# Softmax normalisation on the Pool engine: a negated masked weight replaces the subtracted product, and the drain moves to the diagonal step

A Trainium2 kernel in raw Bass, reviewed for correctness before it was run.

## The reference

~~~python
import numpy as np
import jax
import jax.numpy as jnp
def _softmax(x, axis=-1):
    return jax.nn.softmax(x, axis=axis)
def _gelu(x):
    return jax.nn.gelu(x, approximate=True)
def _silu(x):
    return jax.nn.silu(x)
def _sigmoid(x):
    return jax.nn.sigmoid(x)
def _layernorm(x, axis=-1, eps=1e-05):
    m = jnp.mean(x, axis=axis, keepdims=True)
    v = jnp.var(x, axis=axis, keepdims=True)
    return (x - m) / jnp.sqrt(v + eps)
def _scatter_add(tgt, idx, src, axis=0):
    return tgt.at[idx].add(src)
def _segment_sum(src, seg, n):
    return jax.ops.segment_sum(src, seg, n)
kernel_name = 'mk_sandwich_d1_jaxref_r4_e9ebc0'
def setup_inputs(seed: int=0):
    np.random.seed(seed)
    _w = jnp.asarray
    def _L0_attn_setup():
        import jax, jax.numpy as jnp
        import numpy as np
        B, S, HIDDEN = (2, 512, 1024)
        TP = 2
        PART = HIDDEN // TP
        NUM_HEADS = 16 // TP
        HEAD_DIM = PART // NUM_HEADS
        MASKED_BIAS = -10000.0
        key = jax.random.key(seed)
        k_x, k_wq, k_bq, k_wo, k_bo = jax.random.split(key, 5)
        x = jax.random.normal(k_x, (B, S, HIDDEN), dtype=jnp.float32)
        w_qkv = jax.random.normal(k_wq, (3 * PART, HIDDEN), dtype=jnp.float32) * 0.02
        b_qkv = jax.random.normal(k_bq, (3 * PART,), dtype=jnp.float32) * 0.02
        w_o = jax.random.normal(k_wo, (HIDDEN, PART), dtype=jnp.float32) * 0.02
        b_o = jax.random.normal(k_bo, (HIDDEN,), dtype=jnp.float32) * 0.02
        return {'x': x, 'w_qkv': w_qkv, 'b_qkv': b_qkv, 'w_o': w_o, 'b_o': b_o}
    _L0_attn_in = _L0_attn_setup()
    def _L0_ffn_setup():
        import jax, jax.numpy as jnp
        import numpy as np
        RANKS = (8, 16, 32, 64)
        TOPK = 1
        SCALING = 1.0 / 4
        key = jax.random.key(seed)
        ks = jax.random.split(key, 7)
        D_IN, D_OUT, MAX_R, N_RANKS = (1024, 1024, 64, len(RANKS))
        B_, S_ = (4, 512)
        return {'hidden_states': jax.random.normal(ks[0], (B_, S_, D_IN), jnp.float32), 'W': jax.random.normal(ks[1], (D_OUT, D_IN), jnp.float32) * 0.02, 'b': jax.random.normal(ks[2], (D_OUT,), jnp.float32) * 0.02, 'A': jax.random.normal(ks[3], (MAX_R, D_IN), jnp.float32) * 0.02, 'B': jnp.zeros((D_OUT, MAX_R), jnp.float32) + jax.random.normal(ks[4], (D_OUT, MAX_R), jnp.float32) * 0.02, 'gate_w': jax.random.normal(ks[5], (N_RANKS, D_IN), jnp.float32) * 0.02, 'gate_b': jax.random.normal(ks[6], (N_RANKS,), jnp.float32) * 0.02}
    _L0_ffn_in = _L0_ffn_setup()
    _d = {'L0_attn_x': _L0_attn_in['x'], 'L0_attn_w_qkv': _L0_attn_in['w_qkv'], 'L0_attn_b_qkv': _L0_attn_in['b_qkv'], 'L0_attn_w_o': _L0_attn_in['w_o'], 'L0_attn_b_o': _L0_attn_in['b_o'], 'L0_ffn_W': _L0_ffn_in['W'], 'L0_ffn_b': _L0_ffn_in['b'], 'L0_ffn_A': _L0_ffn_in['A'], 'L0_ffn_B': _L0_ffn_in['B'], 'L0_ffn_gate_w': _L0_ffn_in['gate_w'], 'L0_ffn_gate_b': _L0_ffn_in['gate_b']}
    _x0 = _d['L0_attn_x']
    _d['L0_attn_x'] = jax.random.normal(jax.random.fold_in(jax.random.key(seed), 1), (8, 512, 1024), dtype=_x0.dtype)
    del _x0
    return _d
def reference(L0_attn_x, L0_attn_w_qkv, L0_attn_b_qkv, L0_attn_w_o, L0_attn_b_o, L0_ffn_W, L0_ffn_b, L0_ffn_A, L0_ffn_B, L0_ffn_gate_w, L0_ffn_gate_b):
    def _L0_attn_ref(x, w_qkv, b_qkv, w_o, b_o):
        import jax, jax.numpy as jnp
        import numpy as np
        B, S, HIDDEN = (2, 512, 1024)
        TP = 2
        PART = HIDDEN // TP
        NUM_HEADS = 16 // TP
        HEAD_DIM = PART // NUM_HEADS
        MASKED_BIAS = -10000.0
        b, s, _ = x.shape
        qkv = x @ w_qkv.T + b_qkv
        q, k, v = jnp.split(qkv, 3, axis=-1)
        def to_heads(a):
            return a.reshape(b, s, NUM_HEADS, HEAD_DIM).transpose(0, 2, 1, 3)
        q, k, v = (to_heads(q), to_heads(k), to_heads(v))
        scores = jnp.einsum('bhfc,bhtc->bhft', k, q)
        causal = jnp.triu(jnp.ones((s, s), dtype=bool))
        scores = jnp.where(causal[None, None], scores, MASKED_BIAS)
        attn = jax.nn.softmax(scores, axis=-2)
        vals = jnp.einsum('bhft,bhfc->bhtc', attn, v)
        vals = vals.transpose(0, 2, 1, 3).reshape(b, s, PART)
        out = vals @ w_o.T + b_o
        return out
    def _L0_ffn_ref(hidden_states, W, b, A, B, gate_w, gate_b):
        import jax, jax.numpy as jnp
        import numpy as np
        RANKS = (8, 16, 32, 64)
        TOPK = 1
        SCALING = 1.0 / 4
        bsz, seq, d_in = hidden_states.shape
        out = jnp.einsum('bsd,od->bso', hidden_states, W) + b
        x = hidden_states.reshape(-1, d_in)
        scores = x @ gate_w.T + gate_b
        probs = jax.nn.softmax(scores, axis=-1)
        routing_weights, selected = jax.lax.top_k(probs, TOPK)
        routing_weights = routing_weights / jnp.sum(routing_weights, axis=-1, keepdims=True)
        lora_outputs = jnp.stack([x @ A[:r, :].T @ B[:, :r].T for r in RANKS], axis=1)
        sel = jnp.take_along_axis(lora_outputs, selected[:, :, None], axis=1)
        final = jnp.sum(sel * routing_weights[:, :, None], axis=1)
        return out + final.reshape(bsz, seq, -1)
    x = L0_attn_x
    x = x + _layernorm(_L0_attn_ref(_layernorm(x, axis=-1), L0_attn_w_qkv, L0_attn_b_qkv, L0_attn_w_o, L0_attn_b_o), axis=-1)
    x = x + _layernorm(_L0_ffn_ref(_layernorm(x, axis=-1), L0_ffn_W, L0_ffn_b, L0_ffn_A, L0_ffn_B, L0_ffn_gate_w, L0_ffn_gate_b), axis=-1)
    return x
_drawn_inputs = setup_inputs
def setup_inputs(seed=0):
    import zlib
    import numpy as np
    out = dict(_drawn_inputs(seed))
    spreads = {}
    factors = {'L0_ffn_b': 3.238, 'L0_ffn_gate_b': 22.242}
    for name, (base, spread) in spreads.items():
        noise = np.random.default_rng([zlib.crc32(name.encode()), seed]).standard_normal(out[name].shape)
        drawn = base * np.exp(spread * noise) if base else spread * noise
        out[name] = jnp.asarray(drawn.astype(out[name].dtype))
    for name, factor in factors.items():
        out[name] = (out[name] * factor).astype(out[name].dtype)
    return out
~~~

## The kernel before

This version passed the check below.

Parts that the change does not touch are left out, as marked.

~~~python
from collections import namedtuple
from contextlib import ExitStack
import concourse.bass as bass
from concourse import mybir
ALU = mybir.AluOpType
ACT = mybir.ActivationFunctionType
AX = mybir.AxisListType
F32 = mybir.dt.float32
F32R = mybir.dt.float32r
U32 = mybir.dt.uint32
P = 128
EPS = 1e-5
MASKED = -10000.0
Programs = namedtuple("Programs", "sync gpsimd vector scalar tensor last_transposes last_values last_low", defaults=(None,) * 3)
class Constants:
    def __init__(self, nc, ctx, NG, S):
        def sb(name, shape, dt):
            return ctx.enter_context(nc.sbuf_tensor(name, shape, dt))
        self.ident = sb("ident", [P, P], F32)
        self.mhalf = sb("mhalf", [P, 1], F32)
        self.eps = sb("eps", [P, 1], F32)
        self.keep = sb("keep", [P, NG], F32)
        self.vt = sb("vt", [P, S], F32)
class Output:
    AHEAD = 4
    def __init__(self, nc, ctx, whole, S, D, PART, R, NAG):
        def sb(name, shape, dt, c=ctx):
            return c.enter_context(nc.sbuf_tensor(name, shape, dt))
        def sem(name):
            return whole.enter_context(nc.semaphore(name))
        KD, KV = D // P, PART // P
# ... lines 32 to 96 left out
def attention_phase(nc, whole, x, wqkvT, bqk, bv, valsT, wl_late, vals_stored, ps_o, C, W, woT, bo, wagT, BT, gb):
    NB, S, D = x.shape
    E = wqkvT.shape[1]
    PART = E // 3
    HD = 64
    NH = PART // HD
    NPAIR = NH // 2
    KD = D // P
    NT = S // P
    assert NT == 4 and NH == 8 and S == 512
    PT_OFF = [0, 512, 896, 1152]
    PT_N = 1280
    PT_GROUP = [(0, 512), (512, 512), (1024, 256)]
    PT_BLOCKS = [(i, j, PT_OFF[j] + (i - j) * P) for j in range(NT) for i in range(j, NT)]
    S_OFF = {3: 0, 2: 512, 0: 896, 1: 1024}
    LOW_AT, DIAGONAL_AT, ROOM = 10, 20, 26
    WHOLE, FIRST, SECOND = range(KD), range(KD // 2), range(KD // 2, KD)
    BETWEEN = [
# ... lines 115 to 125 left out
    BETWEEN_LAST = [
# ... lines 127 to 132 left out
    TURNED = {2: [(0, 0), None, (0, 1)], 3: [(1, 0), (1, 1), (2, 0)], 4: [(2, 1), (3, 0), (3, 1)]}
    X_SLOT = 5
    BARE = 6
    AHEAD = (1, 2, 3, 6, 7)
    BEHIND = 4
    LATE_EXPS = (BEHIND, BARE + 1)
    SOON = (0, 1, 5)
    SLOTS = len(BETWEEN)
    KEPT = KD - 2
    with ExitStack() as ctx:
        def sb(name, shape, dt, c=ctx):
            return c.enter_context(nc.sbuf_tensor(name, shape, dt))
        def sem(name):
            return whole.enter_context(nc.semaphore(name))
        wh_v = sb("wh_v", [P, KD, PART], F32R)
        wl_v = sb("wl_v", [P, KEPT, PART], F32R)
        with ExitStack() as shared:
            x3 = sb("x3", [P, 2, PART], F32, shared)
        wl_v_late = sb("wl_v_late", [P, KD - KEPT, PART], F32R)
        xs = sb("xs", [P, 3, D], F32)
        wh = sb("wh", [P, KD, 2 * PART], F32R)
        wl = sb("wl", [P, KD, 2 * PART], F32R)
        xTh = sb("xTh", [P, KD, S], F32R)
        xTl = sb("xTl", [P, KD, S], F32R)
        kst, qst = [], []
        for i in range(2):
            kst.append(sb(f"kst{i}", [P, 2, 2, S], F32R))
            qst.append(sb(f"qst{i}", [P, 2, S], F32R))
        RAW = 5
        with ExitStack() as early:
            raw = sb("raw", [P, RAW, 2 * PART], F32, early)
        v = sb("v", [P, NT, NH, 2 * HD], F32R)
        PT = sb("PT", [P, ROOM * P], F32R)
        totals = sb("totals", [P, NH, 2 * HD], F32R)
        vsum = sb("vsum", [P, PART], F32)
        vsum_h = sb("vsum_h", [P, PART], F32R)
        vsum_l = sb("vsum_l", [P, PART], F32R)
        ones = sb("ones", [P, 2], F32R)
        pr = sb("pr", [P, 2, PT_N], F32)
        maskf = sb("maskf", [P, P], F32)
        masked = sb("masked", [P, 1], F32)
        cnt = sb("cnt", [P, 4], F32)
        bqk_s = sb("bqk_s", [P, 2 * NPAIR], F32)
        bv_s = sb("bv_s", [HD, NH], F32)
        stats = sb("stats", [P, NT, 12], F32)
        mv = sb("mv", [P, NT, 2], F32)
        var_eps = sb("var_eps", [P, NT], F32)
        rstd = sb("rstd", [P, NT], F32)
        nmean = sb("nmean", [P, NT], F32)
        shift0 = sb("shift0", [P, 1], F32)
        mone = sb("mone", [P, 1], F32)
        hold = sb("hold", [1, 15], F32)
        nm = sb("nm", [P, 2, 4], F32)
        acc = sb("acc", [P, 2, 4], F32)
        wm = sb("wm", [P, 2, 4], F32)
        cw = sb("cw", [P, 2, 4], F32)
        den = sb("den", [P, 2, 4], F32)
        rden = sb("rden", [P, 2, 4], F32)
        wn = sb("wn", [P, 2, 4], F32R)
        ps_s = ctx.enter_context(nc.psum_tensor("ps_s", [P, 3 * 512], F32))
        ps_j = [ps_o[:, i, :] for i in range(2)]
        ps_t = [ctx.enter_context(nc.psum_tensor(f"ps_t{i}", [P, 512], F32)) for i in range(2)]
        ps_v = ctx.enter_context(nc.psum_tensor("ps_v", [P, 512], F32))
        x_landed = [sem(f"x_landed{i}") for i in range(NT)]
        w_landed = [sem(f"w_landed{i}") for i in range(RAW)]
        bias_landed = sem("bias_landed")
        consts = sem("consts")
        w_hi = sem("w_hi")
        w0_lo = sem("w0_lo")
        w_ready = sem("w_ready")
        mv_ready = sem("mv_ready")
        ve_done = sem("ve_done")
        x0_shift = sem("x0_shift")
        x0_first = sem("x0_first")
        xn_ready = sem("xn_ready")
        t_full = [sem(f"t_full{i}") for i in range(2)]
        t_hi = sem("t_hi")
        t_lo = sem("t_lo")
        x0_full = sem("x0_full")
        x0_hi = sem("x0_hi")
        x0_lo = sem("x0_lo")
        x_full = sem("x_full")
        x_raw = sem("x_raw")
        x_read = sem("x_read")
        x_hi_act = sem("x_hi_act")
        x_hi_pool = sem("x_hi_pool")
        x_lo_dve = sem("x_lo_dve")
        x_lo_pool = sem("x_lo_pool")
        wl_back = sem("wl_back")
        k_full = sem("k_full")
        k_high = sem("k_high")
        k_low = sem("k_low")
        q_full = sem("q_full")
        q_high = sem("q_high")
        q_low = sem("q_low")
        v_full = sem("v_full")
        v_high = sem("v_high")
        v_low = sem("v_low")
        vsum_ready = sem("vsum_ready")
        vsum_high = sem("vsum_high")
        vsum_low = sem("vsum_low")
        totals_full = sem("totals_full")
        totals_high = sem("totals_high")
        totals_low = sem("totals_low")
        k_dup = [sem(f"k_dup{i}") for i in range(2)]
        s_done = sem("s_done")
        held = sem("held")
        mask_done = sem("mask_done")
        max_done = sem("max_done")
        nm_ready = sem("nm_ready")
        exp_done = sem("exp_done")
        cw_done = sem("cw_done")
# ... lines 245 to 254 left out
        HIGH_ROWS = [PT[:, PT_OFF[j]:PT_OFF[j] + (NT - j) * P] for j in range(NT)]
        LOW_ROWS = [PT[:, LOW_AT * P + PT_OFF[j]:LOW_AT * P + PT_OFF[j] + (NT - j) * P] for j in range(NT)]
        HIGH_GROUPS = [PT[:, o:o + n] for o, n in PT_GROUP]
        LOW_GROUPS = [PT[:, LOW_AT * P + o:LOW_AT * P + o + n] for o, n in PT_GROUP]
        DIAGONALS = [PT[:, (DIAGONAL_AT + 3 * q) * P:(DIAGONAL_AT + 3 * q + 3) * P] for q in range(2)]
# ... lines 260 to 262 left out
        W_CHUNKS = [[k] for k in range(KD)] + [[k, k + 1] for k in range(0, KD, 2)]
# ... lines 264 to 292 left out
        X_BANK = {(0, 0): 1, (0, 1): 1, (1, 0): 0, (1, 1): 0, (2, 1): 1, (3, 0): 1, (3, 1): 1}
# ... lines 294 to 373 left out
                store_vals(4, b)
                sp.wait_ge(W.x1_done, 4)
                sp.dma_start(W.xs[0][:, :], xf[P:2 * P, :]).then_inc(W.x_landed[0], 16)
                sp.wait_ge(W.v_ready, 3)
                load_vals(4)
                for h in (5, 6, 7):
                    store_vals(h, b)
            def load_w(n):
                if n == RAW:
                    sp.wait_ge(w0_lo, 1)
                elif n > RAW:
                    sp.wait_ge(w_ready, n - RAW)
                ks = W_CHUNKS[n]
                if len(ks) == 1:
                    source = wqkvT[ks[0] * P:(ks[0] + 1) * P, 0:2 * PART]
                else:
                    source = wqkvT[ks[0] * P:(ks[0] + 2) * P, 2 * PART:3 * PART].rearrange("(k p) c -> p k c", p=P)
                sp.dma_start(raw_chunk(n), source).then_inc(w_landed[n % RAW], 16)
            for t in range(3):
                load_x(t, 0)
            load_x(3, 0)
            for n in range(3):
                load_w(n)
            sp.dma_start(bqk_s[:, :], bqk).then_inc(bias_landed, 16)
            sp.dma_start(bv_s[:, :], bv).then_inc(bias_landed, 16)
            for n in range(3, len(W_CHUNKS)):
                load_w(n)
            dup_k(0, 0)
            sp.wait_ge(w_ready, len(W_CHUNKS) - 1)
            sp.dma_start(wl_late[:, :, :], wl_v_late[:, :, :].bitcast(F32)).then_inc(wl_back, 16)
            dup_k(1, 0)
            with sp.Fori(0, NB - 1) as b:
                body(b)
            last_body(NB - 1)
        def gpsimd(pool):
            def layernorm(t, b):
                n, q = 4 * b + t, t
                pool.wait_ge(mv_ready, n + 1)
                pool.tensor_tensor(var_eps[:, q:q + 1], mv[:, q, 1:2], eps[:, :], ALU.add).then_inc(ve_done, 1)
                pool.tensor_tensor(nmean[:, q:q + 1], mv[:, q, 0:1], mone[:, :], ALU.mult)
                pool.wait_ge(ve_done, n + 1)
                pool.tensor_tensor(rstd[:, q:q + 1], var_eps[:, q:q + 1], mhalf[:, :], ALU.pow)
                pool.drain()
                if isinstance(b, int) and n == 0:
                    pool.tensor_tensor(shift0[:, :], nmean[:, q:q + 1], rstd[:, q:q + 1], ALU.mult).then_inc(x0_shift, 1)
                    return
                at = x_tile(t, b)
                pool.tensor_scalar(at, at, nmean[:, q:q + 1], rstd[:, q:q + 1], ALU.add, ALU.mult)\
                    .then_inc(xn_ready, 1)
            def denominator(h, b):
                H, q = 8 * b + h, h % 2
                pool.wait_ge(exp_done, H + 1)
                pool.tensor_tensor(cw[:, q, :], wm[:, q, :], cnt[:, :], ALU.mult).then_inc(cw_done, 1)
                pool.wait_ge(cw_done, H + 1)
                pool.tensor_tensor(den[:, q, :], cw[:, q, :], acc[:, q, :], ALU.add).then_inc(den_ready, 1)
            def weights(h, b):
                H, q = 8 * b + h, h % 2
                pool.wait_ge(rden_ready, H + 1)
                pool.tensor_tensor(wn[:, q, :], wm[:, q, :], rden[:, q, :], ALU.mult)
            def diagonal(h, b):
                H, q = 8 * b + h, h % 2
                pool.wait_ge(pv_done, H + 1)
                pool.tensor_tensor(DIAGONALS[q].rearrange("p (i t) -> p i t", i=3),
                                   ident[:, :].unsqueeze(1).to_broadcast([P, 3, P]),
                                   wn[:, q, 0:3].bitcast(F32).unsqueeze(2).to_broadcast([P, 3, P]), ALU.mult)\
                    .then_inc(d_ready, 1)
            def normalise(h, b):
                H, q = 8 * b + h, h % 2
                pool.drain()
                for i in range(NT):
                    at = pr[:, q, S_OFF[i]:S_OFF[i] + (i + 1) * P]
                    last = pool.tensor_scalar(at, at, rden[:, q, i:i + 1], wn[:, q, i:i + 1].bitcast(F32),
                                              ALU.mult, ALU.subtract)
                last.then_inc(p_ready, 1)
            def split_x(g, b, tiles):
                for t in tiles:
                    if g == 0 or t == 1:
                        pool.wait_ge(x_hi_act, 6 * b + 4 * g + t - 5)
                    else:
                        pool.wait_ge(q_full, 4 * b)
                        pool.wait_ge(x_raw, 8 * b - 6 + 2 * t)
                        pool.tensor_tensor(hold[:, 1 + t:2 + t], mone[0:1, :], mone[0:1, :], ALU.mult)
                        pool.tensor_scalar(x_place(xTh, t, g), x_turned(t, b, g), 1.0, 1.0, ALU.mult, ALU.mult)\
                            .then_inc(x_hi_pool, 1)
                        pool.wait_ge(x_hi_pool, 2 * b + t - 3)
                    pool.tensor_tensor(x_place(xTl, t, g), x_turned(t, b, g), x_place(xTh, t, g).bitcast(F32),
                                       ALU.subtract).then_inc(x_lo_pool, 1)
            def body(b):
                for h in range(NH):
                    if h == X_SLOT:
                        split_x(0, b + 1, (0, 1))
                        split_x(1, b + 1, (2, 3))
                    denominator(h, b)
                    if h == X_SLOT:
                        split_x(1, b + 1, (1,))
                    weights(h, b)
                    normalise(h, b)
                    if h < 4:
                        layernorm(h, b + 1)
                    diagonal(h, b)
            def next_low(n):
                _, _, raw_place, hi, lo = W.chunks[n]
                pool.wait_ge(next_hi, n + 1)
                pool.tensor_tensor(lo, raw_place, hi.bitcast(F32), ALU.subtract).then_inc(next_lo_pool, 1)
            def tile_scale(c, row, n):
                pool.wait_ge(W.mv_ready[c], n + 1)
                pool.tensor_tensor(W.var_eps[row], W.mv[row][:, 1:2], eps[:, :], ALU.add)
                pool.drain()
                pool.tensor_tensor(W.rstd[row], W.var_eps[row], mhalf[:, :], ALU.pow)
                pool.drain()
                pool.tensor_scalar(W.shift[row], W.mv[row][:, 0:1], W.rstd[row], -1.0, ALU.mult, ALU.mult)\
                    .then_inc(W.ln_ready[c], 1)
            def tile_residual(n):
                pool.wait_ge(W.x_landed[0], 16 * (n + 1))
                for half in range(2):
                    pool.wait_ge(W.z_done, 2 + 2 * n + half + 1)
                    cols = slice(PART * half, PART * half + PART)
                    pool.tensor_tensor(W.x1[n][:, cols], W.xs[0][:, cols], W.z[:, cols], ALU.add).then_inc(W.x1_done, 1)
            def last_body(b):
                turns = ((W.z_done, 2), (W.zf_done, 2), (W.out_done, 2), (W.x2_full, 2), (W.x1_done, 2),
                         (W.out_stored[0], 16), (W.out_stored[1], 16), (W.f_done, 3))
                for at, (done, turn) in enumerate(turns):
                    pool.memset(hold[:, 5 + at:6 + at], 0.0).then_inc(done, turn)
                for h in range(NH):
                    if h >= 5:
                        if h == 6:
                            tile_scale(0, 0, 0)
                        pool.wait_ge(nm_ready, 8 * b + h + 1)
# ... lines 502 to 519 left out
            pool.memset(mhalf[:, :], -0.5).then_inc(consts, 1)
            pool.memset(mone[:, :], -1.0).then_inc(consts, 1)
            pool.memset(eps[:, :], EPS).then_inc(consts, 1)
            pool.memset(C.keep[:, :], 1.0).then_inc(consts, 1)
            pool.memset(masked[:, :], MASKED).then_inc(consts, 1)
            for i in range(NT):
                pool.memset(cnt[:, i:i + 1], float(S - (i + 1) * P)).then_inc(consts, 1)
            pool.memset(wm[:, :, :], 0.0).then_inc(consts, 1)
            pool.memset(ones[:, :].bitcast(F32), 1.0).then_inc(consts, 1)
            pool.memset(hold[:, 1:2], 0.0).then_inc(vals_ready, 1)
# ... lines 530 to 540 left out
            pool.wait_ge(w_hi, 1)
            pool.tensor_tensor(wl_chunk(0), raw_chunk(0), wh_chunk(0).bitcast(F32), ALU.subtract).then_inc(w0_lo, 1)
            with pool.Fori(0, NB - 1) as b:
                body(b)
            last_body(NB - 1)
        def vector(dve):
            def layernorm_stats(t, b):
# ... lines 548 to 551 left out
                for i in range(2):
                    dve.bn_stats(stats[:, q, 6 * i:6 * i + 6], x_half(t, b, i))
                dve.drain()
                dve.bn_aggr(mv[:, q, :], stats[:, q, :]).then_inc(mv_ready, 1)
            def x0_low(t):
                for g in range(2):
                    dve.wait_ge(x0_hi, 2 * t + g + 1)
                    dve.tensor_tensor(x_place(xTl, t, g), x0_bank(t, g)[:, :].rearrange("p (k t) -> p k t", k=4),
                                      x_place(xTh, t, g).bitcast(F32), ALU.subtract).then_inc(x_lo_dve, 1)
            def x_back(t, g, b):
                dve.wait_ge(x_full, 8 * b - 7 + 2 * t + g)
                dve.tensor_copy(x_half(t, b, g), x_bank(t, g)[:, :]).then_inc(x_raw, 1)
            def x_low(g, b):
                for t in ((2, 3) if g == 0 else (0,)):
                    dve.wait_ge(x_hi_act, 6 * b + 4 * g + t - 5)
                    dve.tensor_tensor(x_place(xTl, t, g), x_turned(t, b, g), x_place(xTh, t, g).bitcast(F32),
                                      ALU.subtract).then_inc(x_lo_dve, 1)
            def p_lo(h, g, b):
                n = PT_GROUP[g][1] // P
                dve.wait_ge(t_hi, 3 * (8 * b + h) + g + 1)
                dve.tensor_tensor(LOW_GROUPS[g].rearrange("p (n c) -> p n c", n=n),
                                  ps_t[g % 2][:, 0:n * P].rearrange("p (n c) -> p n c", n=n),
                                  HIGH_GROUPS[g].bitcast(F32), ALU.subtract).then_inc(t_lo, 1)
            def q_lo(p, b):
                dve.wait_ge(q_high, 4 * b + p + 1)
                for s in range(2):
                    own, other = (slice(0, HD), slice(HD, P)) if s == 0 else (slice(HD, P), slice(0, HD))
                    last = dve.scalar_tensor_tensor(
                        out=qst[p % 2][other, s, :], in0=q_bank(p, b)[own, :], scalar=bqk_s[own, p:p + 1],
                        in1=qst[p % 2][own, s, :].bitcast(F32), op0=ALU.add, op1=ALU.subtract)
                last.then_inc(q_low, 1)
            def k_lo(p, b):
                dve.wait_ge(k_high, 4 * b + p + 1)
                for s in range(2):
                    own = slice(0, HD) if s == 0 else slice(HD, P)
                    last = dve.scalar_tensor_tensor(
                        out=kst[p % 2][own, s, 1, :], in0=k_bank(p, b)[own, :],
                        scalar=bqk_s[own, NPAIR + p:NPAIR + p + 1],
                        in1=kst[p % 2][own, s, 0, :].bitcast(F32), op0=ALU.add, op1=ALU.subtract)
                last.then_inc(k_low, 1)
            def v_lo(t, b):
                dve.wait_ge(v_high, 4 * b + t + 1)
                if t > 0:
                    dve.wait_ge(v_low, 4 * b + t)
                    done = dve.tensor_tensor(vsum[:, :], ps_j[t % 2][:, :], vsum[:, :], ALU.add)
                    if t == NT - 1:
                        done.then_inc(vsum_ready, 1)
                dve.tensor_tensor(v[:, t, :, HD:2 * HD], ps_j[t % 2][:, :].rearrange("p (h c) -> p h c", h=NH),
                                  v[:, t, :, 0:HD].bitcast(F32), ALU.subtract).then_inc(v_low, 1)
            def vsum_lo(b):
                dve.wait_ge(vsum_high, b + 1)
                dve.tensor_tensor(vsum_l[:, :], vsum[:, :], vsum_h[:, :].bitcast(F32), ALU.subtract).then_inc(vsum_low, 1)
            def totals_lo(b):
                dve.wait_ge(totals_high, b + 1)
                dve.tensor_tensor(totals[:, :, HD:2 * HD], ps_t[1][:, :].rearrange("p (h c) -> p h c", h=NH),
                                  totals[:, :, 0:HD].bitcast(F32), ALU.subtract).then_inc(totals_low, 1)
            def scores_max(h, b):
                H, q = 8 * b + h, h % 2
# ... lines 610 to 613 left out
                diag = ps_s[:, 384:1536].rearrange("p (i c) -> p i c", c=384)[:, :, 0:P]
                dve.copy_predicated(diag, m.unsqueeze(1).to_broadcast([P, 3, P]),
                                    masked[:, :].unsqueeze(1).to_broadcast([P, 3, P])).then_inc(mask_done, 1)
                dve.copy_predicated(ps_s[:, 896:1024], m, masked[:, :].to_broadcast([P, P])).then_inc(mask_done, 1)
                dve.wait_ge(mask_done, 2 * H + 2)
                for i in range(NT):
# ... lines 620 to 624 left out
            def reciprocal(h, b):
                dve.wait_ge(den_ready, 8 * b + h + 1)
                dve.reciprocal(rden[:, h % 2, :], den[:, h % 2, :]).then_inc(rden_ready, 1)
            def vals_sum(h, b):
                H = 8 * b + h
                dve.wait_ge(vlo_done, H + 1)
                dve.wait_ge(vals_stored, 16 + 16 * H)
                dve.scalar_tensor_tensor(out=vt[0:HD, :], in0=ps_v[0:HD, :], scalar=bv_s[:, h:h + 1],
                                         in1=vt[HD:P, :], op0=ALU.add, op1=ALU.add).then_inc(vals_ready, 1)
            def next_low(n):
                _, _, raw_place, hi, lo = W.chunks[n]
                dve.wait_ge(next_hi, n + 1)
                dve.tensor_tensor(lo, raw_place, hi.bitcast(F32), ALU.subtract).then_inc(next_lo, 1)
            def tile_vals_low(n):
                dve.wait_ge(W.v_hi, n + 1)
                dve.tensor_tensor(W.vl[:, n % 2, :, :], W.vraw[:, n % 2, :, :], W.vh[:, n % 2, :, :].bitcast(F32),
                                  ALU.subtract).then_inc(W.v_ready, 1)
            def tile_out(n, half, statistics=True):
                cols = slice(PART * half, PART * half + PART)
                if n == 0 and half == 0:
                    dve.wait_ge(W.bo_landed, 16)
                dve.wait_ge(W.o_full, 2 * n + half + 1)
                dve.tensor_tensor(W.y[n][:, cols], ps_j[half][:, :], W.bo_s[:, cols], ALU.add).then_inc(W.y_done, 1)
                if not statistics:
                    return
                dve.drain()
                dve.bn_stats(W.stats[0][:, 6 * half:6 * half + 6], W.y[n][:, cols])
                if half == 1:
                    dve.drain()
                    dve.bn_aggr(W.mv[n], W.stats[0]).then_inc(W.mv_ready[0], 1)
            def tile_statistics(n):
                for half in range(2):
                    dve.wait_ge(W.x1_done, 2 + 2 * n + half + 1)
                    dve.bn_stats(W.stats[1][:, 6 * half:6 * half + 6], W.x1[n][:, PART * half:PART * half + PART])
                dve.drain()
                dve.bn_aggr(W.mv[4], W.stats[1]).then_inc(W.mv_ready[1], 1)
            def product_statistics(n):
                for half in range(2):
                    dve.bn_stats(W.stats[0][:, 6 * half:6 * half + 6], W.y[n][:, PART * half:PART * half + PART])
                dve.drain()
                dve.bn_aggr(W.mv[n], W.stats[0]).then_inc(W.mv_ready[0], 1)
            def tile_low():
                for g in range(2):
                    dve.wait_ge(W.x2_hi, g + 1)
                    dve.tensor_tensor(W.x2Tl[0][:, 4 * g:4 * g + 4, :],
                                      ps_s[:, 512 * g:512 * g + 512].rearrange("p (k t) -> p k t", k=4),
                                      W.x2Th[0][:, 4 * g:4 * g + 4, :].bitcast(F32), ALU.subtract).then_inc(W.x2_lo, 1)
            def lows(h, part, b):
                for kind, p, row, ks in between(BETWEEN, h, part, b):
# ... lines 674 to 798 left out
            def split_w(n):
                dve.wait_ge(w_hi, n + 1)
                dve.tensor_tensor(wl_chunk(n), raw_chunk(n), wh_chunk(n).bitcast(F32), ALU.subtract)\
                    .then_inc(w_ready, 1)
            for t in range(3):
# ... lines 804 to 820 left out
        def scalar(act):
# ... lines 822 to 874 left out
            def exps(h, b):
                H, q = 8 * b + h, h % 2
                act.wait_ge(nm_ready, H + 1)
                act.activation(wm[:, q, 0:3], nm[:, q, 0:3], ACT.Exp, bias=masked[:, :])
                for i in range(NT):
                    n = (i + 1) * P
# ... lines 881 to 883 left out
            def vals_lo_part(h, b):
                H = 8 * b + h
# ... lines 886 to 1054 left out
        def last_low(dve):
            _, _, raw_place, hi, lo = W.chunks[W.B]
            dve.wait_ge(next_hi, W.B + 1)
            dve.tensor_tensor(lo, raw_place, hi.bitcast(F32), ALU.subtract).then_inc(next_lo, 1)
        def values(pe, h, b):
            H = 8 * b + h
# ... lines 1061 to 1073 left out
        def value_totals(pe, b):
            pe.wait_ge(vsum_low, b + 1)
            pe.wait_ge(t_lo, 3 * 8 * b + 2)
            for part in (vsum_h, vsum_l):
                last = pe.matmul(ps_t[1][:, :], ones[:, 0:1].to_broadcast([P, P]), part[:, :],
                                 start=(part is vsum_h), stop=(part is vsum_l))
            last.then_inc(totals_full, 1)
        def transpose_p(pe, h, g, b):
            H = 8 * b + h
# ... lines 1083 to 1088 left out
            o, n = PT_GROUP[g]
            for i, j, at in PT_BLOCKS:
                if o <= at < o + n:
                    last = pe.transpose(ps_t[g % 2][:, at - o:at - o + P],
                                        pr[:, h % 2, S_OFF[i] + j * P:S_OFF[i] + (j + 1) * P], ident[:, :])
            last.then_inc(t_full[g % 2], 1)
# ... lines 1095 to 1332 left out
def output_phase(nc, whole, x, valsT, vals_stored, ps_o, C, W, bf, out):
    NB, S, D = x.shape
    PART = valsT.shape[1]
    R = W.R
    RANKS = (8, 16, 32, 64)
    NG = len(RANKS)
    NAG = W.wagh.shape[2]
    GW = NAG // 3
# ... lines 1341 to 1343 left out
    BANK_COLS = [(0, GW), (GW, 2 * GW), (2 * GW, D)]
    BANK_ORDER = (2, 0, 1)
    KD = D // P
    KV = PART // P
    H = 512
    LAST_PIECES = [(0, H), (H, H + H // 2), (H + H // 2, D)]
    with ExitStack() as ctx:
        def sb(name, shape, dt, c=ctx):
            return c.enter_context(nc.sbuf_tensor(name, shape, dt))
        def sem(name):
            return whole.enter_context(nc.semaphore(name))
# ... lines 1355 to 1375 left out
        ps_f = ctx.enter_context(nc.psum_tensor("ps_f", [P, 3, 512], F32))
        ps_x = ctx.enter_context(nc.psum_tensor("ps_x", [P, 2, 512], F32))
        ps_u = ctx.enter_context(nc.psum_tensor("ps_u", [P, 512], F32))
# ... lines 1379 to 1396 left out
        AHEAD = W.AHEAD
# ... lines 1398 to 1433 left out
        def gpsimd(pool):
            def layernorm_scale(c, b, i):
                r = row(c, i)
                pool.wait_ge(mv_ready[c], 4 * b + i + 1)
                pool.tensor_tensor(var_eps[r], mv[r][:, 1:2], eps[:, :], ALU.add)
                pool.drain()
                pool.tensor_tensor(rstd[r], var_eps[r], mhalf[:, :], ALU.pow)
                pool.drain()
                pool.tensor_scalar(shift[r], mv[r][:, 0:1], rstd[r], -1.0, ALU.mult, ALU.mult)\
                    .then_inc(ln_ready[c], 1)
            def first_residual(b, i):
# ... lines 1445 to 1447 left out
                for half in range(2):
                    pool.wait_ge(z_done, 2 + 2 * (4 * b + i) + half + 1)
                    cols = slice(H * half, H * half + H)
                    pool.tensor_tensor(x1[i % 4][:, cols], xs[(i + 1) % 2][:, cols], z[:, cols], ALU.add).then_inc(x1_done, 1)
            def second_residual(b, i):
                n = 4 * b + i
                for half in range(2):
                    pool.wait_ge(zf_done, 2 + 2 * n + half + 1)
                    cols = slice(H * half, H * half + H)
                    pool.tensor_tensor(x1[i % 4][:, cols], x1[i % 4][:, cols], f[:, cols], ALU.add)\
                        .then_inc(out_done, 1)
            def body(b, last):
# ... lines 1460 to 1477 left out
        def vector(dve, last_low):
            def half_statistics(c, t, i):
                dve.bn_stats(stats[c][:, 6 * i:6 * i + 6], t[:, H * i:H * i + H])
            def mean_and_variance(c, i):
                dve.drain()
                dve.bn_aggr(mv[row(c, i)], stats[c]).then_inc(mv_ready[c], 1)
            def attention_out(b, i):
                n, at = 4 * b + i, y[i % 4]
                dve.wait_ge(z_done, 2 * n - 4)
                for half in range(2):
                    dve.wait_ge(o_full, 2 * n + half + 1)
                    dve.tensor_tensor(at[:, H * half:H * half + H], ps_o[:, half, :], bo_s[:, H * half:H * half + H],
                                      ALU.add).then_inc(y_done, 1)
                    dve.drain()
                    half_statistics(0, at, half)
                mean_and_variance(0, i)
            def route(n):
                dve.wait_ge(u_full, n + 1)
                dve.tensor_tensor(scores[:, :], ps_f[:, 2, G0:G0 + NG], gb_s[:, :], ALU.add)
                dve.drain()
                pairs = scores[:, :].rearrange("p (a c) -> p c a", c=2)
                dve.tensor_tensor(pmax[:, :], pairs[:, 0, :], pairs[:, 1, :], ALU.max)
                dve.drain()
                dve.tensor_tensor(tmax[:, 0:1], pmax[:, 1:2], scores[:, 1:2], ALU.max)
                dve.tensor_tensor(tmax[:, 1:2], pmax[:, 0:1], scores[:, 2:3], ALU.max)
                dve.drain()
                dve.tensor_tensor(keep[:, 1:2], tmax[:, 0:1], scores[:, 0:1], ALU.is_gt)
                dve.tensor_tensor(keep[:, 2:3], pmax[:, 1:2], pmax[:, 0:1], ALU.is_gt)
                dve.tensor_tensor(keep[:, 3:4], scores[:, 3:4], tmax[:, 1:2], ALU.is_gt)
                dve.drain()
                for r, (lo, hi) in enumerate(zip((0,) + RANKS, RANKS)):
                    dve.tensor_scalar(um[:, lo:hi], ps_f[:, 2, U0 + lo:U0 + hi], keep[:, r:r + 1], None, ALU.mult)
                dve.drain()
                dve.tensor_copy(us[:, 0:R].bitcast(F32R), um[:, :])
                dve.drain()
                dve.tensor_tensor(us[:, R:2 * R].bitcast(F32R), um[:, :], us[:, 0:R], ALU.subtract)\
                    .then_inc(us_ready, 1)
            def second_layernorm(b, i):
# ... lines 1516 to 1519 left out
            def x2_low(b, i):
                for g in range(2):
                    dve.wait_ge(x2_hi, 2 * (4 * b + i) + g + 1)
                    dve.tensor_tensor(x2Tl[i % 2][:, 4 * g:4 * g + 4, :],
                                      ps_x[:, g, :].rearrange("p (k t) -> p k t", k=4),
                                      x2Th[i % 2][:, 4 * g:4 * g + 4, :].bitcast(F32), ALU.subtract).then_inc(x2_lo, 1)
            def v_low(b, i):
                dve.wait_ge(v_hi, 4 * b + i + 1)
                dve.tensor_tensor(vl[:, i % 2, :, :], vraw[:, i % 2, :, :], vh[:, i % 2, :, :].bitcast(F32),
                                  ALU.subtract).then_inc(v_ready, 1)
            def ffn_out(b, i):
                n = 4 * b + i
                dve.wait_ge(out_done, 2 + 2 * n)
                dve.wait_ge(bias_landed, 16)
                for m, g in enumerate(BANK_ORDER):
                    lo, hi = BANK_COLS[g]
                    dve.wait_ge(f_full, 3 * n + m + 1)
                    dve.tensor_tensor(f[:, lo:hi], ps_f[:, g, 0:hi - lo], bf_s[:, lo:hi], ALU.add).then_inc(f_done, 1)
                dve.drain()
                for half in range(2):
                    half_statistics(2, f, half)
                mean_and_variance(2, i)
            def last_ffn_out(b, i):
                n = 4 * b + i
                dve.wait_ge(out_done, 2 + 2 * n)
                for ms in ((0, 1), (2,)):
                    for m in ms:
                        lo, hi = BANK_COLS[BANK_ORDER[m]]
                        dve.wait_ge(f_full, 3 * n + m + 1)
                        dve.tensor_tensor(f[:, lo:hi], ps_f[:, BANK_ORDER[m], 0:hi - lo], bf_s[:, lo:hi], ALU.add)\
                            .then_inc(f_done, 1)
                    dve.drain()
                    for m in ms:
                        lo, hi = BANK_COLS[BANK_ORDER[m]]
                        dve.bn_stats(bank_stats[:, 6 * m:6 * m + 6], f[:, lo:hi])
                dve.drain()
                if i < 3:
                    dve.bn_aggr(mv[row(2, i)], bank_stats[:, :]).then_inc(mv_ready[2], 1)
            def last_out(b, i):
                r = row(2, i)
                dve.bn_aggr(mv[r], bank_stats[:, :])
                dve.drain()
                dve.tensor_scalar(var_eps[r], mv[r][:, 1:2], EPS, None, ALU.add).then_inc(mv_ready[2], 1)
                dve.tensor_scalar(shift[r], mv[r][:, 0:1], -1.0, None, ALU.mult).then_inc(minus_mean, 1)
                dve.wait_ge(ln_ready[2], 4 * b + i + 1)
                for piece, (lo, hi) in enumerate(LAST_PIECES):
                    dve.wait_ge(centred, 1 if hi <= H else 2)
                    dve.scalar_tensor_tensor(out=x1[i][:, lo:hi], in0=f[:, lo:hi], scalar=rstd[r], in1=x1[i][:, lo:hi],
                                             op0=ALU.mult, op1=ALU.add).then_inc(out_done, 1)
            def body(b, last, first=False):
                for i in range(4):
# ... lines 1571 to 1655 left out
        def tensor(pe, last_transposes, last_values):
# ... lines 1657 to 1684 left out
            LOW_READY = {4: 1, 5: 2}
# ... lines 1686 to 1744 left out
def build(nc, valsT, wl_late, out, x, wqkvT, bqk, bv, woT, bo, wagT, bf, gb, BT):
    with ExitStack() as whole:
        C = Constants(nc, whole, gb.shape[0], x.shape[1])
        with ExitStack() as room:
            W = Output(nc, room, whole, *x.shape[1:], woT.shape[0], BT.shape[0], wagT.shape[1])
        vals_stored = whole.enter_context(nc.semaphore("vals_stored"))
        ps_o = whole.enter_context(nc.psum_tensor("ps_o", [P, 2, 512], F32))
# ... lines 1752 to 1775 left out
def kernel(L0_attn_x, L0_attn_w_qkv, L0_attn_b_qkv, L0_attn_w_o, L0_attn_b_o, L0_ffn_W, L0_ffn_b, L0_ffn_A,
# ... lines 1777 to 1797 left out
    aps = {k: nc.dram_tensor(f"in_{k}", a.shape, mybir.dt.from_np(a.dtype), kind="ExternalInput").ap()
           for k, a in arrays.items()}
    valsT = nc.dram_tensor("valsT", (x.shape[0], part, x.shape[1]), F32, kind="Internal").ap()
    wl_late = nc.dram_tensor("wl_late", (P, 2, part), F32, kind="Internal").ap()
    out = nc.dram_tensor("out", x.shape, F32, kind="ExternalOutput").ap()
# ... lines 1803 to 1806 left out
~~~

## The change

The per-head normalisation used to compute `pr * rden - wn`, so it had to wait until `wn = wm * rden` was finished. The new form computes `(pr + nwm) * rden` with `nwm = -wm`, which is available before the reciprocal comes back from the Vector engine. `wn` is then needed only by `diagonal`, so the drain moves there and the four large `tensor_scalar` instructions can start sooner after `rden_ready`.

~~~diff
--- before.py
+++ after.py
@@ -185,8 +185,9 @@
         nm = sb("nm", [P, 2, 4], F32)
         acc = sb("acc", [P, 2, 4], F32)
         wm = sb("wm", [P, 2, 4], F32)
         cw = sb("cw", [P, 2, 4], F32)
+        nwm = sb("nwm", [P, 2, 4], F32)
         den = sb("den", [P, 2, 4], F32)
         rden = sb("rden", [P, 2, 4], F32)
         wn = sb("wn", [P, 2, 4], F32R)
         ps_s = ctx.enter_context(nc.psum_tensor("ps_s", [P, 3 * 512], F32))
@@ -425,26 +426,26 @@
                 pool.wait_ge(exp_done, H + 1)
                 pool.tensor_tensor(cw[:, q, :], wm[:, q, :], cnt[:, :], ALU.mult).then_inc(cw_done, 1)
                 pool.wait_ge(cw_done, H + 1)
                 pool.tensor_tensor(den[:, q, :], cw[:, q, :], acc[:, q, :], ALU.add).then_inc(den_ready, 1)
+                pool.tensor_tensor(nwm[:, q, :], wm[:, q, :], mone[:, :].to_broadcast([P, 4]), ALU.mult)
             def weights(h, b):
                 H, q = 8 * b + h, h % 2
                 pool.wait_ge(rden_ready, H + 1)
                 pool.tensor_tensor(wn[:, q, :], wm[:, q, :], rden[:, q, :], ALU.mult)
             def diagonal(h, b):
                 H, q = 8 * b + h, h % 2
+                pool.drain()
                 pool.wait_ge(pv_done, H + 1)
                 pool.tensor_tensor(DIAGONALS[q].rearrange("p (i t) -> p i t", i=3),
                                    ident[:, :].unsqueeze(1).to_broadcast([P, 3, P]),
                                    wn[:, q, 0:3].bitcast(F32).unsqueeze(2).to_broadcast([P, 3, P]), ALU.mult)\
                     .then_inc(d_ready, 1)
             def normalise(h, b):
                 H, q = 8 * b + h, h % 2
-                pool.drain()
                 for i in range(NT):
                     at = pr[:, q, S_OFF[i]:S_OFF[i] + (i + 1) * P]
-                    last = pool.tensor_scalar(at, at, rden[:, q, i:i + 1], wn[:, q, i:i + 1].bitcast(F32),
-                                              ALU.mult, ALU.subtract)
+                    last = pool.tensor_scalar(at, at, nwm[:, q, i:i + 1], rden[:, q, i:i + 1], ALU.add, ALU.mult)
                 last.then_inc(p_ready, 1)
             def split_x(g, b, tiles):
                 for t in tiles:
                     if g == 0 or t == 1:
~~~

## The check

The check is the build for the chip, then a run in the instruction-level simulator with its race detector on. The run must end, and the outputs must be finite and agree with the reference within bounds. The ways it can end:

A. it passes
B. a data race: two accesses to the same memory (SBUF, PSUM or DRAM) that nothing orders, a PSUM bank conflict among them
C. a semaphore race: a wait that different increments can meet, or an increment or clear that is not ordered with a wait and can change what the wait sees
D. deadlock or hang: instructions wait on each other for ever, whether the build finds the cycle, the simulator stops, or the run times out
E. NaN or inf turns up in an output or on the way
F. wrong values: finite, but they differ from the reference by more than the check allows
G. a read of memory that was never written or still holds another tile's data, or an access out of bounds
H. the build refuses the kernel: no space, an operand or instruction that the hardware rules do not allow, or a check of the builder such as low-precision accumulation
I. the chip stops the program with an error

## The review, before the run

**Algebra and numerics.** `(p - wm) * rden` equals `p * rden - wm * rden`, with comparable rounding. The operand order `nwm, rden, ALU.add, ALU.mult` matches that formula. Column 3 of `wm` is set to 0, so `nwm` there is -0.0, which is harmless. No new division or overflow appears.

**Shapes and space.** `mone[:, :].to_broadcast([P, 4])` matches `nwm[:, q, :]`, and both pointer scalars are F32. `nwm` adds 32 bytes per partition. The visible attention tensors already come to roughly 217 KiB, so space is tight but probably sufficient.

**`rden`.** It is written by DVE `reciprocal`, which increments `rden_ready`. Pool waits `rden_ready >= H + 1` in `weights`, ahead of `normalise`. Safe.

**`wn`.** It is written in `weights` and read in `diagonal`, which now opens with `pool.drain()`. Safe, including for h >= 4, where no `layernorm` drain intervenes.

**`wm`.** The new read sits between the `den` and `wn` instructions on Pool. The existing read in `weights` comes later, so whatever holds back ACT's write for head h+2 covers the new read too.

**`nwm`, write after read.** `denominator(h+2)` rewrites slot q after `normalise(h)`. The drains in `diagonal(h)` and `diagonal(h+1)` lie between. Safe.

**Semaphore counts.** No increment or wait was added or removed. `den_ready`, `rden_ready`, `p_ready` and `d_ready` keep one increment per head. The moved drain waits only on Pool's own earlier work, so it closes no cycle.

**`nwm`, read after write: the least trusted place.** In `body`, the Pool stream for h = 0 is:

1. `den ... .then_inc(den_ready, 1)`
2. `nwm = wm * mone`, with no increment
3. `wait_ge(rden_ready, H + 1)`
4. `wn = wm * rden`
5. `tensor_scalar(at, at, nwm[:, q, i:i + 1], rden...)`

Instruction 5 reads what instruction 2 wrote, and no drain lies between. The candidate order is the wait at 3. Its chain is `den` complete, `den_ready`, DVE `reciprocal`, `rden_ready`, Pool. That chain starts at `den`, which is issued before `nwm`. With H = 0, `den_ready` reaches 1 and `rden_ready` reaches 1 without `nwm` having completed. Had `nwm` preceded `den`, the increment would have covered it.

The deleted drain at the head of `normalise` would also have ordered it. The new drain in `diagonal` comes after all four reads. At h = `X_SLOT`, `split_x` falls between, but the other heads have nothing.

Whether program order on one engine is enough can be judged from the kernel itself. Pool waits on its own `cw_done` between `cw` and `den`, on its own `ve_done`, and drains between the [P,1] steps of `tile_scale`.

An intervening instruction is not treated as enough either. In `v_lo` the accumulation of `vsum` waits on `v_low` although the subtraction into `v` lies between. The change itself keeps a drain for `wn` across four large instructions.

The Trainium skill's GPSIMD Engine Reference says that an instruction's completion gates whatever waits on its semaphore and does not hold back the next Pool instruction. Here the same Q7 core owns the same partitions, and the round trip through DVE makes a late `nwm` unlikely in time. The values would therefore probably be right, but a detector that works from orderings has no edge between the write and the read.

**Remaining doubt.** The detector might accept program order within Pool for the same partitions, in which case the version passes.

A 15%, B 77%, C 1%, D 1%, E 1%, F 1%, G 1%, H 3%, I 0%

Forecast: B

## The result

The version failed with a data race.

~~~text
RaceCondition: Single-core race (core 0)
READ(nwm) without proper synchronization with prior op WRITE(nwm) which is Pool instruction #45, but this READ is only synchronized with Pool instructions through #44.
Prior Instruction I-561 :  PL TensorTensor out=[dt.float32@nwm_set:[[8, 128], [1, 4]]] in=[dt.float32@wm_set:[[8, 128], [1, 4]], dt.float32@mone_set:[[1, 128], [0, 4]]] op=AluOpType.mult 
Current Instruction I-564 :  PL TensorScalarPtr out=[dt.float32@pr_set+896:[[2560, 128], [1, 128]]] in=[dt.float32@pr_set+896:[[2560, 128], [1, 128]], dt.float32@nwm_set:[[8, 128], [1, 1]], dt.float32@rden_set:[[8, 128], [1, 1]]] op0=AluOpType.add reverse0=False op1=AluOpType.mult reverse1=False apply_transpose=False is_tensor_scalar_addr=False is_scalar_tensor_tensor=False is_tensor_tensor_scan=False negate_second_output=False 
~~~

## The repair

A later version passed the same check. Against the failing version:

~~~diff
--- before.py
+++ after.py
@@ -428,26 +428,26 @@
                 pool.wait_ge(cw_done, H + 1)
                 pool.tensor_tensor(den[:, q, :], cw[:, q, :], acc[:, q, :], ALU.add).then_inc(den_ready, 1)
                 pool.tensor_tensor(nwm[:, q, :], wm[:, q, :], mone[:, :].to_broadcast([P, 4]), ALU.mult)
             def weights(h, b):
                 H, q = 8 * b + h, h % 2
                 pool.wait_ge(rden_ready, H + 1)
                 pool.tensor_tensor(wn[:, q, :], wm[:, q, :], rden[:, q, :], ALU.mult)
             def diagonal(h, b):
                 H, q = 8 * b + h, h % 2
-                pool.drain()
                 pool.wait_ge(pv_done, H + 1)
                 pool.tensor_tensor(DIAGONALS[q].rearrange("p (i t) -> p i t", i=3),
                                    ident[:, :].unsqueeze(1).to_broadcast([P, 3, P]),
                                    wn[:, q, 0:3].bitcast(F32).unsqueeze(2).to_broadcast([P, 3, P]), ALU.mult)\
                     .then_inc(d_ready, 1)
             def normalise(h, b):
-                H, q = 8 * b + h, h % 2
+                q = h % 2
+                pool.drain()
                 for i in range(NT):
                     at = pr[:, q, S_OFF[i]:S_OFF[i] + (i + 1) * P]
                     last = pool.tensor_scalar(at, at, nwm[:, q, i:i + 1], rden[:, q, i:i + 1], ALU.add, ALU.mult)
                 last.then_inc(p_ready, 1)
             def split_x(g, b, tiles):
                 for t in tiles:
                     if g == 0 or t == 1:
                         pool.wait_ge(x_hi_act, 6 * b + 4 * g + t - 5)
                     else:
~~~

## Which parts matter

Each of these was run through the same check:

- only the part of the repair at lines 437 to 437 (from `pool.drain()`) of the failing version: failed with a data race, as before
- only the part of the repair at lines 444 to 444 (from `H, q = 8 * b + h, h % 2`) of the failing version: passed the check

## Why

**The fault.** The change adds a writer of `nwm` at the end of `denominator`:

`pool.tensor_tensor(nwm[:, q, :], wm[:, q, :], mone[:, :].to_broadcast([P, 4]), ALU.mult)`

It carries no increment. The reader is the `tensor_scalar` in `normalise`, which takes `nwm[:, q, i:i + 1]` as its first pointer scalar. The same change removes `pool.drain()` from the head of `normalise` and puts one at the head of `diagonal`, after the reads.

**How the message comes about.** Between writer and reader in `body`, at every head but `X_SLOT`, the Pool stream has one ordering candidate, `pool.wait_ge(rden_ready, H + 1)` in `weights`. Its chain is `den` with `.then_inc(den_ready, 1)`, then the Vector engine's `wait_ge(den_ready, ...)` and `reciprocal`, then `rden_ready`.

The chain leaves Pool at `den`. The `nwm` instruction is issued directly after `den`, so the chain says nothing about its completion.

The tool gives these numbers: the write is "Pool instruction #45", and the read "is only synchronized with Pool instructions through #44". That fits `den` as #44. The message does not name #44, so this is inferred from the code order.

**Which read.** The operand `pr_set+896` has 896 = `S_OFF[0]`, and slot q = 1 would start 1280 elements later. So the read is the i = 0 instruction of `normalise` for an even head. The message alone does not tell which even head or which batch.

**The repair.** It has two parts, and each was run alone.

- Removing the drain from `diagonal` alone failed with a data race as before. That part does not bear on the fault.
- The part at the head of `normalise` alone passed. It adds `pool.drain()` before the four `tensor_scalar` instructions and rewrites the assignment of `q`. The drain is the cure. Dropping the unused `H` has no effect on ordering.

The drain stands after the `nwm` write and before its first read, so it makes Pool finish the write. That is a real ordering edge, not a silenced check.

The same drain also follows the write of `wn` in `weights` and precedes its read in `diagonal`. That is enough for the full repair to pass without a drain in `diagonal`. Whether the chain from `p_ready` to `pv_done` also orders that pair cannot be told, since its lines are left out. With the drain kept there, as in the second run, it is redundant for this check.

**What it costs.** With the drain back at the head of `normalise`, the large instructions again wait for `wn` to finish, although they no longer read it. No timing is shown.

**Other remedies.** Issuing the `nwm` instruction before `den` should let the `den_ready` chain cover it for this check, since the tool counts synchronisation "through" an instruction number. An increment on the `nwm` write with a Pool wait on it before the reads should also do. Neither was run, and whether the `pv_done` wait alone would order `wn` before its read in `diagonal` is not shown.

**Not settled.** The failing run stopped at one report. Whether its values would have been right is not shown.

## On a chip

Nothing shown settles whether a chip would read a stale `nwm`. The Trainium skill's GPSIMD Engine Reference says that completion gates only what waits on an instruction's semaphore, but its measured stale reads are of partitions that a different core wrote, whereas here each core reads its own. In the code the Pool wait that ends a round trip through the Vector engine, begun at `den`, and the `wn` instruction lie between, so harm looks unlikely in time, yet no line shown guarantees the order.

## The review in hindsight

The forecast was right, and so was the cause. The deciding step was to list the Pool instructions in issue order and ask where the only wait's chain began: "That chain starts at `den`, which is issued before `nwm`." The tool's #45 against #44 says the same.

The second useful step was to read the kernel's own habits. Its waits on `cw_done` and `ve_done` on Pool and on `v_low` on the Vector engine, each for the waiting engine's own earlier work, showed that program order was not being relied on there.

The review also saw that the deleted drain would have ordered the read and that the new one comes after all four reads. The run with only the `normalise` part confirms the first of these; the second is read from the code.

One line was not closed. The space item gave "roughly 217 KiB" and "probably sufficient" without a limit to compare against. That was settled when this version built and its run got as far as the race detector.

## What to carry to other kernels

When a drain or wait moves, list every write that it used to cover, and check each one's first read against the new position, including values that the same change introduces. A round trip through another engine covers at most the instructions up to the one that carries the increment, so a write issued just after that instruction is left out. Program order on Pool did not satisfy the race detector for this read after a write. For each such pair, check that a drain, or a wait whose increment covers the write, lies between the two.
